# A change to a kernel

A Trainium2 kernel in Tile. Each change is traced through the code before it is run; then its result is given, and at the end why.

## The inputs

From the reference program:

~~~python
kernel_name = 'mk_prb_d1_jaxref_r4_eb16c9'
_drawn_inputs = setup_inputs
def setup_inputs(seed: int=0):
    np.random.seed(seed)
    _w = jnp.asarray
    def _L0_attn_setup():
        import jax, jax.numpy as jnp
        import numpy as np
        D_MODEL = 256
        STATE_DIM = 64
        BATCH = 4
        SEQ_LEN = 1024
        key = jax.random.key(seed)
        k_u, k_B, k_C = jax.random.split(key, 3)
        u = jax.random.normal(k_u, (BATCH, SEQ_LEN, D_MODEL), dtype=jnp.float32)
        log_lambda = jnp.linspace(2.94, 4.6, STATE_DIM, dtype=jnp.float32)
        B_w = jax.random.normal(k_B, (STATE_DIM, D_MODEL), dtype=jnp.float32) / np.sqrt(D_MODEL)
        C_w = jax.random.normal(k_C, (D_MODEL, STATE_DIM), dtype=jnp.float32) / np.sqrt(STATE_DIM)
        D = jnp.ones((D_MODEL,), dtype=jnp.float32)
        return {'u': u, 'log_lambda': log_lambda, 'B_w': B_w, 'C_w': C_w, 'D': D}
    _L0_attn_in = _L0_attn_setup()
    def _L0_ffn_setup():
        import jax, jax.numpy as jnp
        import numpy as np
        B, S, D, E, F = (4, 512, 256, 8, 1024)
        MIN_CAPACITY = 4
        def _make_waff():
            g = D // E
            scale = E / D
            w = np.zeros((E, D), np.float32)
            for i in range(E):
                w[i, i * g:(i + 1) * g] = scale
            return jnp.asarray(w)
        key = jax.random.key(seed)
        ks = jax.random.split(key, 6)
        inputs = jax.random.normal(ks[0], (B, S, D), dtype=jnp.float32)
        W1 = jax.random.normal(ks[1], (E, D, F), dtype=jnp.float32) * (1.0 / np.sqrt(D))
        b1 = jnp.zeros((E, F), dtype=jnp.float32)
        W2 = jax.random.normal(ks[2], (E, F, D), dtype=jnp.float32) * (1.0 / np.sqrt(F))
        b2 = jnp.zeros((E, D), dtype=jnp.float32)
        return {'inputs': inputs, 'waff': _make_waff(), 'W1': W1, 'b1': b1, 'W2': W2, 'b2': b2, 'affinity_threshold': jnp.float32(0.5)}
    _L0_ffn_in = _L0_ffn_setup()
    _d = {'L0_attn_u': _L0_attn_in['u'], 'L0_attn_log_lambda': _L0_attn_in['log_lambda'], 'L0_attn_B_w': _L0_attn_in['B_w'], 'L0_attn_C_w': _L0_attn_in['C_w'], 'L0_attn_D': _L0_attn_in['D'], 'L0_ffn_waff': _L0_ffn_in['waff'], 'L0_ffn_W1': _L0_ffn_in['W1'], 'L0_ffn_b1': _L0_ffn_in['b1'], 'L0_ffn_W2': _L0_ffn_in['W2'], 'L0_ffn_b2': _L0_ffn_in['b2'], 'L0_ffn_affinity_threshold': _L0_ffn_in['affinity_threshold']}
    _x0 = _d['L0_attn_u']
    _d['L0_attn_u'] = jax.random.normal(jax.random.fold_in(jax.random.key(seed), 1), (16, 512, 256), dtype=_x0.dtype)
    del _x0
    return _d
def setup_inputs(seed=0):
    import zlib
    import numpy as np
    out = dict(_drawn_inputs(seed))
    spreads = {'L0_attn_D': (1.0, 0.2), 'L0_ffn_b1': (0.0, 0.302), 'L0_ffn_b2': (0.0, 0.1)}
    factors = {}
    for name, (base, spread) in spreads.items():
        noise = np.random.default_rng([zlib.crc32(name.encode()), seed]).standard_normal(out[name].shape)
        drawn = base * np.exp(spread * noise) if base else spread * noise
        out[name] = jnp.asarray(drawn.astype(out[name].dtype))
    for name, factor in factors.items():
        out[name] = (out[name] * factor).astype(out[name].dtype)
    return out
~~~

## The kernel

This version passes the check below. Parts that the changes do not touch are left out, as marked.

~~~python
from contextlib import ExitStack
import concourse.bass as bass
import concourse.tile as tile
from concourse import mybir
from concourse._compat import with_exitstack
from concourse.masks import make_identity
F32 = mybir.dt.float32
BF16 = mybir.dt.bfloat16
I32 = mybir.dt.int32
AF = mybir.ActivationFunctionType
ALU = mybir.AluOpType
AX = mybir.AxisListType
P = 128
B, S, D = 16, 512, 256
NS = 64
NE = 8
NF = 1024
NC = S // P
NT = B * NC
NTOK = B * S
ND = D // P
NFC = NF // P
HB = B // 2
HT = NT // 2
HTOK = NTOK // 2
PAIR = 2 * P
NP1 = 9
NP2 = (NTOK - NP1 * PAIR) // PAIR
NSING = (NTOK - NP1 * PAIR + NE * (P - 1)) // P - 2 * NP2
NG2 = NP2 + NSING
NSELDOM = 2
NHI1 = 2 * NP1
NHI2 = 2 * NP2 + NSING
WROW = ND * NF + NFC * D + NFC
NST = 4
ROW = NST + D
FAR = 16384.0
BIG = 8192.0
LN_EPS = 1e-5
AFF_EPS = 1e-9
MIN_CAPACITY = 4.0
CH = 8
# ... lines 43 to 58 left out
):
    nc = tc.nc
    PSUM = bass.MemoryType.PSUM
    dram = ctx.enter_context(tc.tile_pool(name="dram", bufs=1, space=bass.MemoryType.DRAM))
    row_d = dram.tile([NTOK, ROW], F32, name="row_d")
    st_d = dram.tile([HTOK, NST], F32, name="st_d")
    z_d = dram.tile([NE, D], F32, name="z_d")
    x_rows = xp.rearrange("q p (k d) -> (q p k) d", d=D)
    const = ctx.enter_context(tc.tile_pool(name="const", bufs=1))
    wpool = ctx.enter_context(tc.tile_pool(name="wpool", bufs=3))
    xsp = ctx.enter_context(tc.tile_pool(name="xs", bufs=3))
    hid = ctx.enter_context(tc.tile_pool(name="hid", bufs=2))
    held = ctx.enter_context(tc.tile_pool(name="held", bufs=NP1))
    ps_x = ctx.enter_context(tc.tile_pool(name="ps_x", bufs=1, space=PSUM))
    ps_h = ctx.enter_context(tc.tile_pool(name="ps_h", bufs=2, space=PSUM))
    ps_o = ctx.enter_context(tc.tile_pool(name="ps_o", bufs=1, space=PSUM))
    ps_f = ctx.enter_context(tc.tile_pool(name="ps_f", bufs=1, space=PSUM))
    ps_m = ctx.enter_context(tc.tile_pool(name="ps_m", bufs=1, space=PSUM))
    front_pools = ExitStack()
    fcon = front_pools.enter_context(tc.tile_pool(name="fcon", bufs=1))
    ident = const.tile([P, P], F32, name="ident")
    make_identity(nc, ident)
    ones = const.tile([P, P], F32, name="ones")
    nc.gpsimd.memset(ones, 1.0)
    wcat = fcon.tile([P, ND, NS + NE], F32, name="wcat")
    cw_sb = fcon.tile([P, D], F32, name="cw_sb")
    d_sb = const.tile([P, D], F32, name="d_sb")
    lam = const.tile([P, 1], F32, name="lam")
    thr_sb = const.tile([P, 1], F32, name="thr_sb")
    b1_sb = const.tile([P, NE, NFC], F32, name="b1_sb")
    b2_sb = const.tile([NE, D], F32, name="b2_sb")
    nc.scalar.dma_start(out=wcat[:, :, :NS], in_=bwT.rearrange("(dc p) n -> p dc n", p=P))
    nc.scalar.dma_start(out=wcat[:, :, NS:], in_=waffT.rearrange("(dc p) e -> p dc e", p=P))
    for h in range(2):
        nc.scalar.dma_start(out=lam[h * NS : (h + 1) * NS, :], in_=log_lambda.unsqueeze(1))
        nc.scalar.dma_start(out=cw_sb[h * NS : (h + 1) * NS, :], in_=cwT)
    nc.scalar.dma_start(out=d_sb, in_=dskip.partition_broadcast(P))
    nc.scalar.dma_start(out=thr_sb, in_=thr.partition_broadcast(P))
    nc.scalar.dma_start(out=b1_sb, in_=b1.rearrange("p (e c) -> p e c", e=NE))
    nc.scalar.dma_start(out=b2_sb, in_=b2)
    def iota(pattern, name, mult=0, base=0, dt=F32):
        t = const.tile([P] + [n for _, n in pattern], dt, name=name)
        nc.gpsimd.iota(t, pattern, base=base, channel_multiplier=mult, allow_small_or_imprecise_dtypes=True)
        return t
    nc.scalar.activation(lam, lam, AF.Exp, scale=-1.0)
    nc.vector.tensor_scalar_add(lam, lam, 1.0)
    nc.vector.reciprocal(lam, lam)
    ones_s = const.tile([P, S], F32, name="ones_s")
    nc.vector.memset(ones_s, 1.0)
    lam_all = fcon.tile([P, S], F32, name="lam_all")
    nc.vector.tensor_scalar(lam_all, ones_s, lam, None, ALU.mult)
    wide = fcon.tile([P, 2, ND, P], F32, name="wide")
    nc.vector.memset(wide, 0.0)
    wmean = fcon.tile([P, NS + NE], F32, name="wmean")
    wn = const.tile([P, NE], F32, name="wn")
    with tc.tile_pool(name="ps_w", bufs=1, space=PSUM) as ps_w:
        pw = ps_w.tile([P, 2, NS + NE], F32, name="pw")
        for dc in range(ND):
            nc.tensor.matmul(out=pw[:, 0, :], lhsT=ones, rhs=wcat[:, dc, :], start=(dc == 0), stop=(dc == ND - 1))
        nc.vector.tensor_scalar(wmean, pw[:, 0, :], -1.0 / D, None, ALU.mult)
        for dc in range(ND):
            nc.vector.tensor_add(wide[:, 0, dc, 0 : NS + NE], wcat[:, dc, :], wmean)
            nc.vector.tensor_add(wide[:, 1, dc, NS : 2 * NS], wcat[:, dc, :NS], wmean[:, :NS])
            nc.vector.tensor_add(wide[:, 1, dc, 0:NE], wcat[:, dc, NS:], wmean[:, NS:])
        wsq = fcon.tile([P, ND, NE], F32, name="wsq")
        nc.vector.tensor_mul(wsq, wcat[:, :, NS:], wcat[:, :, NS:])
        for dc in range(ND):
            nc.tensor.matmul(out=pw[:, 1, :NE], lhsT=ones, rhs=wsq[:, dc, :], start=(dc == 0), stop=(dc == ND - 1))
        wss = const.tile([P, NE], F32, name="wss")
        nc.vector.tensor_copy(wss, pw[:, 1, :NE])
        wr = const.tile([P, NE], F32, name="wr")
# ... lines 130 to 139 left out
    ones_b = const.tile([P, P], BF16, name="ones_b")
    nc.vector.tensor_copy(ones_b, ones)
    tri = const.tile([P, P], BF16, name="tri")
    nc.gpsimd.affine_select(
        out=tri, in_=ones_b, compare_op=ALU.is_gt, fill=0.0, base=0, pattern=[[1, P]], channel_multiplier=-1
    )
    vals = const.tile([P, 2, HT, 2], BF16, name="vals")
    u_i = iota([[1, NC], [NC, 2]], "u_i", mult=2 * NC, dt=I32)
    v_i = iota([[0, 1]], "v_i", mult=1, dt=I32)
    v_t = iota([[HB * NC // 2, 2], [0, NC], [NC, HB // 2], [0, 2]], "v_t", base=1)
    v_f = const.tile([P, 1], F32, name="v_f")
    nc.vector.tensor_single_scalar(u_i, u_i, 255, ALU.bitwise_and)
# ... lines 152 to 154 left out
    vals6 = vals.rearrange("p h (c q s) k -> p h c q s k", c=NC, s=2)
    for hf in range(2):
        nc.vector.tensor_copy(vals6[:, hf, :, :, :, 0], u_i.unsqueeze(2).to_broadcast([P, NC, HB // 2, 2]))
        nc.vector.tensor_scalar(vals6[:, hf, :, :, :, 1], v_t[:, hf], v_f, None, ALU.add)
    mvr = const.tile([P, B, NC, NST], F32, name="mvr")
    eps4 = const.tile([P, 1], F32, name="eps4")
    nc.vector.memset(eps4, 0.25 * LN_EPS)
    half = const.tile([P, 1], F32, name="half")
    nc.vector.memset(half, 0.5)
    one = const.tile([P, 1], F32, name="one")
    nc.vector.memset(one, 1.0)
    numr = const.tile([P, S], F32, name="numr")
    aff = const.tile([P, 2, NC, HB, NE], F32, name="aff")
    disp = const.tile([P, 2, HT, NE], BF16, name="disp")
    rank = const.tile([P, 2, NE, HT], F32, name="rank")
    base1 = const.tile([P, NE], F32, name="base1")
    lo1 = const.tile([P, NT, P], BF16, name="lo1")
    pt1 = const.tile([P, HT, 2, NHI1], BF16, name="pt1")
    lo = const.tile([P, 2, HT], F32, name="lo")
    n1 = const.tile([P, NE], F32, name="n1")
    p1 = const.tile([P, NE], F32, name="p1")
    inv1 = const.tile([P, NHI1], I32, name="inv1")
    out1 = const.tile([P, NHI1], I32, name="out1")
    inv_g = const.tile([P, NHI2], I32, name="inv_g")
    inv_s = const.tile([P, NHI2], I32, name="inv_s")
    gei1 = const.tile([P, NP1], I32, name="gei1")
    gei2 = const.tile([P, NG2], I32, name="gei2")
    singles = const.tile([P, 1], I32, name="singles")
    mslot1 = const.tile([P, NHI1], F32, name="mslot1")
    mslot2 = const.tile([P, NHI2], F32, name="mslot2")
    call = const.tile([P, D], F32, name="call")
    lead = [0.0]
    def pe(work):
        lead[0] += work
    def dve(work):
        lead[0] -= work
    NQ = B // 2
    xts, x4s, burs, hTs, halfs, prss, rows_out = {}, {}, {}, {}, {}, {}, {}
    def load_x(q, x4=None):
        for h in range(2):
            t = x4[h] if x4 else fx.tile([P, NC, D], F32, name="x4", bufs=4)
            nc.sync.dma_start(out=t, in_=xp[q].rearrange("p (h c d) -> p h c d", h=2, c=NC)[:, h])
            x4s[q, h] = t
    def load_xt(q, xt2=None):
        xts[q] = xt2 or fx.tile([P, 2, ND, S], F32, name="xt2", bufs=2)
        nc.sync.dma_start(out=xts[q], in_=xt[q].rearrange("p (h dc s) -> p h dc s", h=2, dc=ND))
    def project(q, parts=(0, 1)):
        if 0 in parts:
            burs[q] = held.tile([P, S], F32, name="bur", tag="y")
        bur = burs[q]
        for h in parts:
            pb = (ps_f, ps_m)[h].tile([P, S], F32, name="pb", tag="fm"[h])
            pe(1.9)
            m = P if h else NS + NE
            for dc in range(ND):
                nc.tensor.matmul(
                    out=pb[:m, :],
                    lhsT=wide[:, h, dc, :m],
                    rhs=xts[q][:, h, dc, :],
                    start=(dc == 0),
                    stop=(dc == ND - 1),
                )
            rows = slice(h * NS, (h + 1) * NS)
            nrow = (1 - h) * NS
            npart = fin.tile([P, S], F32, name="npart", bufs=3)
            nc.scalar.copy(npart[nrow : nrow + NE, :], pb[nrow : nrow + NE, :])
            k = 2 * q + h
            queue = nc.gpsimd if q < NQ // 2 else nc.scalar
            queue.dma_start(out=numr[k * NE : (k + 1) * NE, :], in_=npart[nrow : nrow + NE, :])
            nc.scalar.copy(bur[rows, :], pb[rows, :])
    def moments(q, parts=(0, 1)):
        for h in parts:
            st = fin.tile([P, NC, 6], F32, name="st", bufs=2)
            for c in range(NC):
                nc.vector.bn_stats(out=st[:, c, :], in_=x4s[q, h][:, c, :])
            for c in range(NC):
                nc.vector.bn_aggr(out=mvr[:, 2 * q + h, c, 0:2], in_=st[:, c, :])
            dve(1.8)
    def roots(q):
        r0 = fin.tile([P, 2, NC], F32, name="r0", bufs=4)
        r2 = fin.tile([P, 2, NC], F32, name="r2", bufs=4)
        var = mvr[:, 2 * q : 2 * (q + 1), :, 1]
        nc.vector.tensor_scalar(r2, var, 0.25, 0.25 * LN_EPS, ALU.mult, ALU.add)
        sd = mvr[:, 2 * q : 2 * (q + 1), :, 3]
        if q >= NQ // 2:
            root = half.unsqueeze(1).to_broadcast([P, 2, NC])
            nc.gpsimd.tensor_tensor(r0, r2, root, ALU.pow)
            r3 = fin.tile([P, 2, NC], F32, name="r3", bufs=2)
            nc.gpsimd.tensor_scalar_max(r3, var, 1e-30)
            nc.gpsimd.tensor_tensor(sd, r3, root, ALU.pow)
        else:
            nc.scalar.activation(r0, var, AF.Sqrt, scale=0.25, bias=eps4)
            nc.scalar.activation(sd, var, AF.Sqrt)
        halfs[q] = r0, r2
    def inverses(q):
        r0, r2 = halfs[q]
        r1 = fin.tile([P, 2, NC], F32, name="r1", bufs=2)
        nc.vector.reciprocal(r1, r0)
        nc.vector.tensor_mul(r1, r1, r2)
        nc.vector.tensor_add(r1, r1, r0)
        nc.vector.reciprocal(mvr[:, 2 * q : 2 * (q + 1), :, 2], r1)
        if q < NQ // 2:
            nc.gpsimd.dma_start(
                out=st_d[2 * q * S : 2 * (q + 1) * S, :].rearrange("(p t) k -> p (t k)", p=P),
                in_=mvr[:, 2 * q : 2 * (q + 1), :, :].rearrange("p b c k -> p (b c k)"),
            )
    def scaled(q, bank=None, tag="f"):
        prs = (bank or ps_f).tile([P, NC, P], F32, name="prs", tag=tag)
        pe(1.1)
        for c in range(NC):
            for h in range(2):
                nc.tensor.matmul(
                    out=prs[h * NS : (h + 1) * NS, c, :],
                    lhsT=mvr[:, 2 * q + h, c, 2:3].to_broadcast([P, NS]),
                    rhs=ident,
                    start=True,
                    stop=True,
                )
        prss[q] = prs
    def recur(q):
        dve(2.4)
        nc.vector.tensor_mul(burs[q], burs[q], prss[q].rearrange("n c p -> n (c p)"))
        hT = hTs[q] = fin.tile([P, S], F32, name="hT", bufs=3)
        nc.vector.tensor_tensor_scan(
            out=hT, data0=lam_all, data1=burs[q], initial=0.0, op0=ALU.mult, op1=ALU.add
        )
    def outputs(q, parts=(0, 1)):
        hTc = hTs[q].rearrange("n (c p) -> n c p", c=NC)
        if 0 in parts:
            rows_out[q] = fin.tile([P, 2, NC, ROW], F32, name="yrow", bufs=2)
            nc.scalar.copy(rows_out[q][:, :, :, 0:NST], mvr[:, 2 * q : 2 * (q + 1), :, :])
        for c2 in parts:
            pe(1.5)
            py = [ps_y.tile([P, 2, D], F32, name=f"py{h}") for h in range(2)]
            for k in range(2):
                c = 2 * c2 + k
                for h in range(2):
                    rows = slice(h * NS, (h + 1) * NS)
                    nc.tensor.matmul(
                        out=py[h][:, k, :], lhsT=hTc[rows, c, :], rhs=cw_sb[rows, :], start=True, stop=True
                    )
            for h in range(2):
                nc.scalar.copy(rows_out[q][:, h, 2 * c2 : 2 * c2 + 2, NST:], py[h])
        if 1 in parts:
            nc.scalar.dma_start(
                out=row_d[2 * q * S : 2 * (q + 1) * S, :].rearrange("(p t) d -> p (t d)", p=P),
                in_=rows_out[q].rearrange("p h c d -> p (h c d)"),
            )
    def urgent():
        return tc.high_priority()
    def small(pool, name, n=NE):
        return pool.tile([P, n], F32, name=name)
    def shifted(pool, name, v, add, bits):
        i = pool.tile([P, NE], I32, name=f"{name}_i")
        r = small(pool, name)
        nc.vector.tensor_scalar(i, v, float(add), None, ALU.add)
        nc.vector.tensor_single_scalar(i, i, bits, ALU.logical_shift_right)
        nc.vector.tensor_copy(r, i)
        return r
    def summed(pool, name, v):
        r = small(pool, name)
        nc.vector.tensor_tensor_scan(
            out=r, data0=ones_s[:, :NE], data1=v, initial=0.0, op0=ALU.mult, op1=ALU.add
        )
        return r
    known = {}
    def ranks(hf, rt, banks, tags):
        shape = [P, NC, HB]
        full = [P, HT, NE]
        def stat(k):
            return mvr[:, hf * HB : (hf + 1) * HB, :, k].rearrange("p b c -> p c b")
        xi = rt.tile(shape, F32, name="xi")
        nc.vector.tensor_scalar_max(xi, stat(3), 1e-30)
# ... lines 328 to 332 left out
        den = rt.tile(full, F32, name="den", tag="den")
        nc.vector.tensor_tensor(
            den,
            xi.rearrange("p c b -> p (c b)").unsqueeze(2).to_broadcast(full),
            wn.unsqueeze(1).to_broadcast(full),
            ALU.mult,
        )
        nc.vector.tensor_scalar_add(den, den, AFF_EPS)
        yield 1.2
        nc.vector.reciprocal(den, den)
        yield 1.8
        nc.vector.tensor_tensor(
            den.rearrange("p (c b) e -> p c b e", c=NC),
            den.rearrange("p (c b) e -> p c b e", c=NC),
            stat(2).unsqueeze(3).to_broadcast([P, NC, HB, NE]),
            ALU.mult,
        )
        yield 0.5
        pn = banks[0].tile([P, NC, HB * NE], F32, name="pn", tag=tags[0])
        rows = slice(hf * HB * NE, (hf + 1) * HB * NE)
        numc = numr.rearrange("k (c p) -> k c p", c=NC)
        for c in range(NC):
            nc.tensor.transpose(pn[:, c, :], numc[rows, c, :], ident[rows, rows])
        yield None
        aff3 = aff[:, hf].rearrange("p c b e -> p (c b) e")
        nc.vector.tensor_tensor(aff3, den, pn.rearrange("p c (b e) -> p (c b) e", e=NE), ALU.mult)
        if hf:
            known["affinities"] = True
        best = rt.tile([P, HT], F32, name="best")
        bneg = rt.tile(full, F32, name="bneg", tag="bneg")
        nc.vector.tensor_reduce(best, aff3, AX.X, ALU.max)
        yield 1.0
        e_neg3 = iota_e.unsqueeze(1).to_broadcast(full)
        nc.vector.tensor_tensor(bneg, aff3, best.unsqueeze(2).to_broadcast(full), ALU.is_equal)
        nc.vector.tensor_mul(bneg, bneg, e_neg3)
        yield 1.0
        nc.vector.tensor_reduce(best, bneg, AX.X, ALU.min)
        nc.vector.tensor_tensor(disp[:, hf], best.unsqueeze(2).to_broadcast(full), e_neg3, ALU.is_equal)
        yield 1.0
        yield None
        by_e = disp[:, hf].rearrange("p t e -> p e t")
        pr = banks[1].tile([P, 2, NE, HT], F32, name="pp", tag=tags[1])
        nc.tensor.matmul(out=pr[:, 1], lhsT=ones_b, rhs=by_e, start=True, stop=True)
        nc.tensor.matmul(out=pr[:, 0], lhsT=tri, rhs=by_e, start=True, stop=True)
        yield None
        run = rt.tile([P, NE, HT], F32, name="run")
# ... lines 379 to 386 left out
        ex = rt.tile([P, NE, HT], F32, name="ex")
        nc.vector.tensor_sub(ex, run, pr[:, 1])
        yield 1.2
        first = small(rt, "first")
        count = small(rt, "count")
        nc.vector.tensor_copy(first, ex[:, :, 0])
        nc.vector.tensor_sub(count, run[:, :, HT - 1], first)
        nc.vector.tensor_add(rank[:, hf], ex, pr[:, 0])
        yield 0.9
        return first, count
    def experts_of(rt, tag, g_e, ge_i, ends):
        for g0, n, end in ends:
            ge = rt.tile([P, n, NE], F32, name=f"ge{tag}{g0}")
            nc.vector.tensor_tensor(
                ge,
                end.unsqueeze(1).to_broadcast([P, n, NE]),
                iota_g[:, :n].unsqueeze(2).to_broadcast([P, n, NE]),
                ALU.is_le,
            )
            nc.vector.tensor_reduce(g_e[:, g0 : g0 + n], ge, AX.X, ALU.add)
        nc.vector.tensor_scalar_min(ge_i, g_e, float(NE - 1))
    def halves(rt, tag, slot, n):
        s_i = rt.tile([P, n], I32, name=f"s_i{tag}")
        hi = rt.tile([P, n], F32, name=f"hi{tag}")
        nc.vector.tensor_copy(s_i, slot)
        nc.vector.tensor_single_scalar(s_i, s_i, 7, ALU.logical_shift_right)
        nc.vector.tensor_copy(hi, s_i)
        return hi
    def low_rows_act(hf, t0):
        rows = lo1[:, hf * HT + t0 : hf * HT + t0 + CH, :]
        for t in range(CH):
            nc.scalar.activation(rows[:, t, :], iota_lo, AF.Abs, scale=-1.0, bias=lo[:, hf, t0 + t : t0 + t + 1])
        nc.scalar.activation(rows, rows, AF.Relu, scale=-1.0, bias=one)
    def low_rows(hf, t0):
        nc.vector.tensor_tensor(
            lo1[:, hf * HT + t0 : hf * HT + t0 + CH, :],
            iota_lo.unsqueeze(1).to_broadcast([P, CH, P]),
            lo[:, hf, t0 : t0 + CH].unsqueeze(2).to_broadcast([P, CH, P]),
            ALU.is_equal,
        )
    def tokens(rt, tag, row, row_i, n):
        k_i = rt.tile([P, n], I32, name=f"k_i{tag}")
        p_i = rt.tile([P, n], I32, name=f"p_i{tag}")
        k = rt.tile([P, n], F32, name=f"k{tag}")
        p = rt.tile([P, n], F32, name=f"p{tag}")
# ... lines 432 to 434 left out
        nc.vector.tensor_copy(k, k_i)
        nc.vector.tensor_copy(p, p_i)
        nc.vector.scalar_tensor_tensor(out=k, in0=k, scalar=float(P - 1), in1=row, op0=ALU.mult, op1=ALU.add)
        nc.vector.scalar_tensor_tensor(out=k, in0=p, scalar=-7.0, in1=k, op0=ALU.mult, op1=ALU.add)
        return k
    def first_routing(rt):
        first, count = yield from ranks(0, rt, (ps_h, ps_h), ("ph", "ph"))
        avail = shifted(rt, "avail", count, 0, 8)
        a_end = summed(rt, "a_end", avail)
        room = small(rt, "room")
        before = small(rt, "before")
        nc.vector.tensor_sub(before, a_end, avail)
        nc.vector.tensor_scalar(room, before, -1.0, float(NP1), ALU.mult, ALU.add)
# ... lines 448 to 452 left out
        nc.vector.scalar_tensor_tensor(
            out=off, in0=before, scalar=float(PAIR), in1=first, op0=ALU.mult, op1=ALU.subtract
        )
        nc.vector.tensor_add(lim, before, p1)
        nc.vector.tensor_scalar_mul(lim, lim, float(PAIR))
        shape = [P, NE, HT]
        slot = rt.tile(shape, F32, name="slot1")
        far = rt.tile(shape, F32, name="far1")
# ... lines 461 to 464 left out
        pos = rt.tile([P, HT], F32, name="pos1")
# ... lines 466 to 471 left out
        eq = rt.tile([P, HT, NHI1], BF16, name="eq1")
# ... lines 473 to 477 left out
        )
        for k in range(2):
            nc.vector.tensor_tensor(
                pt1[:, :, k, :], eq, vals[:, 0, :, k].unsqueeze(2).to_broadcast([P, HT, NHI1]), ALU.mult
            )
        pv = ps_o.tile([P, 2, NHI1], F32, name="pv1", tag="po")
        for t0 in range(0, HT, CH):
            if t0 < HT - CH:
                low_rows(0, t0)
            for t in range(t0, t0 + CH):
                nc.tensor.matmul(
                    out=pv.rearrange("p k h -> p (k h)"),
                    lhsT=lo1[:, t, :],
# ... lines 491 to 496 left out
        nc.vector.tensor_tensor(inv1, token, pv[:, 0, :], ALU.add)
        nc.vector.tensor_copy(n1, count)
        nc.vector.tensor_copy(base1, first)
        yield 0.0
    def second_routing(rt, pt2, ps):
        first, count = yield from ranks(1, rt, (ps, ps), ("m", "m"))
        took = small(rt, "took")
        nc.vector.tensor_scalar_mul(took, p1, float(PAIR))
        left = small(rt, "left")
        nc.vector.tensor_add(left, n1, count)
        nc.vector.tensor_sub(left, left, took)
        q_e = shifted(rt, "q_e", left, P - 1, 8)
# ... lines 509 to 545 left out
        nc.vector.tensor_sub(jump, jump, lim)
        offs = [small(rt, f"off2{hf}") for hf in range(2)]
        nc.vector.tensor_sub(took, bound, took)
        nc.vector.tensor_sub(offs[0], took, base1)
        nc.vector.tensor_sub(offs[1], took, first)
        nc.vector.tensor_add(offs[1], offs[1], n1)
        yield 1.8
# ... lines 553 to 555 left out
        pos = rt.tile([P, 2, HT], F32, name="pos2")
        for hf in range(2):
            shape = [P, NE, HT]
            def over(v):
                return v.unsqueeze(2).to_broadcast(shape)
            slot = rt.tile(shape, F32, name="slot2", tag="den")
            far = rt.tile(shape, F32, name="far2", tag="bneg")
            nc.vector.tensor_tensor(slot, rank[:, hf], over(offs[hf]), ALU.add)
            nc.vector.tensor_tensor(far, slot, over(bound), ALU.is_lt)
            yield 0.9
# ... lines 566 to 570 left out
            yield 0.9
            nc.vector.tensor_mul(slot, slot, disp[:, hf].rearrange("p t e -> p e t"))
            nc.vector.tensor_reduce(pos[:, hf], slot.rearrange("p e t -> p t e"), AX.X, ALU.add)
            yield 1.3
        pos2 = pos.rearrange("p h t -> p (h t)")
# ... lines 576 to 581 left out
        pv = ps.tile([P, 2, NHI2], F32, name="pv2", tag="m")
        def numbers(t0):
            for t in range(t0, t0 + CH):
                nc.tensor.matmul(
                    out=pv.rearrange("p k h -> p (k h)"),
                    lhsT=lo1[:, t, :],
                    rhs=pt2[:, t].rearrange("p k h -> p (k h)"),
                    start=(t == 0),
                    stop=(t == NT - 1),
                )
        for t0 in range(0, NT, CH):
            ts = slice(t0, t0 + CH)
            eq = rt.tile([P, CH, NHI2], BF16, name="eq2", tag="mp", bufs=2)
# ... lines 595 to 628 left out
    def bias_shares(zp):
        gb = zp.tile([P, NE * (NFC * NE + 1)], F32, name="gb", bufs=1)
# ... lines 631 to 636 left out
        fold = zp.tile([P, NE], F32, name="fold", bufs=1)
        nc.vector.tensor_add(fold, ident[:, 0:NE], ident[:, 32 : 32 + NE])
        nc.vector.tensor_add(fold, fold, ident[:, 64 : 64 + NE])
        crow = zp.tile([P, D], F32, name="crow", bufs=1)
        nc.vector.memset(crow, 0.0)
        pz = ps_f.tile([P, 2, D], F32, name="pz", tag="f")
        w2 = {}
        def load_w2(i):
            e, c = divmod(4 * i, NFC)
            w2[i] = zp.tile([P, 4, D], F32, name="w2s", bufs=2)
            k = ND * NF + c * D
            nc.sync.dma_start(
                out=w2[i], in_=w[e * P : (e + 1) * P, k : k + 4 * D].rearrange("p (c d) -> p c d", c=4)
            )
        def products(i):
            for c in range(4):
                m = 4 * i + c
                j = m % 3
                e = m // NFC
                nc.tensor.matmul(
                    out=pz[32 * j : 32 * j + NE, 0, :],
                    lhsT=gb[:, m * NE + 0 : (m + 1) * NE],
                    rhs=w2[i][:, c, :],
                    start=(m < 3),
                    stop=(m >= NE * NFC - 3),
                )
        def shares():
            for j in range(3):
                nc.scalar.copy(crow[32 * j : 32 * j + NE, :], pz[32 * j : 32 * j + NE, 0, :])
            pca = ps_f.tile([P, 2, D], F32, name="pca", tag="f")
            nc.tensor.matmul(out=pca[:, 0, :], lhsT=ones, rhs=crow, start=True, stop=False)
            nc.tensor.matmul(out=pca[:, 0, :], lhsT=ones[:NE, :], rhs=b2_sb, start=False, stop=True)
            nc.tensor.matmul(out=pca[:NE, 1, :], lhsT=fold, rhs=crow, start=True, stop=True)
            nc.scalar.copy(call, pca[:, 0, :])
            z8 = zp.tile([NE, D], F32, name="z8", bufs=1)
            nc.scalar.copy(z8, pca[:NE, 1, :])
            nc.scalar.dma_start(out=z_d, in_=z8)
        return load_w2, products, shares
    def behind(transfer, event):
        if event is not None:
            tc.add_manual_dep(
                transfer.ins,
                event.ins.name,
                mybir.DependencyInfo(mybir.DependencyClass.Sync, mybir.DependencyReason.DATA),
                reason="begun where the queues have room",
            )
    def gather(t, src, idx, event=None):
        begun = nc.gpsimd.indirect_dma_start(
            out=t, out_offset=None, in_=src, in_offset=bass.IndirectOffsetOnAxis(ap=idx, axis=0)
        )
        behind(begun, event)
    def expert(g, gei):
        return nc.sync.value_load(gei[0:1, g : g + 1], min_val=0, max_val=NE - 1)
    def weights(e, event=None):
        ws = wpool.tile([P, WROW], F32, name="ws", tag="ws")
        behind(nc.sync.dma_start(out=ws, in_=w[bass.ds(e * P, P), :]), event)
        return ws
    def bias_row(e):
        zb = fp.tile([P, D], F32, name="zb", bufs=3)
        nc.sync.dma_start(out=zb, in_=z_d[bass.ds(e, 1), :].to_broadcast([P, D]))
        return zb
    def turned(xn, n, px_pool):
        px = px_pool.tile([P, ND, PAIR], F32, name="px", tag="px")
        for dc in range(ND):
            for s in range(n):
                nc.tensor.transpose(px[:, dc, s * P : (s + 1) * P], xn[:, s, dc * P : (dc + 1) * P], ident)
        xsT = hid.tile([P, ND, PAIR], F32, name="xsT")
        pe(0.35 * n)
        dve(0.1 + 0.3 * n)
        return xsT, nc.vector.tensor_copy(xsT[:, :, : n * P], px[:, :, : n * P])
    def hidden(ws, xsT, n, po_pool, between):
# ... lines 708 to 711 left out
        hs = hid.tile([P, NFC, PAIR], F32, name="hs", tag="hs")
        for c2 in range(NFC // 2):
            ph = ps_h.tile([P, 2, PAIR], F32, name="ph", tag="ph")
# ... lines 715 to 730 left out
        po = po_pool.tile([P, 2, D], F32, name="po", tag="po")
# ... lines 732 to 744 left out
    def rows_of(src_x, src_row, inv, k0, n, events, stats_only=False):
        if stats_only:
            xs = xsp.tile([P, 2, D], F32, name="xs")
            yr = xsp.tile([P, 2, NST], F32, name="st")
        else:
            xs = fp.tile([P, 2, D], F32, name="sums", bufs=7)
            yr = fp.tile([P, 2, ROW], F32, name="yr", bufs=4)
        def get(what):
            for s in range(n):
                k = slice(k0 + s, k0 + s + 1)
                event = events[what] if s == 0 else None
                if what == 0:
                    gather(xs[:, s, :], src_x, inv[:, k], event)
                elif stats_only:
                    gather(yr[:, s, :], st_d, inv[:, k], event)
                else:
                    gather(yr[:, s, :], src_row, inv[:, k], event)
        return xs, yr, get
    def normal(xs, st, n):
        xn = xsp.tile([P, 2, D], F32, name="xn", bufs=2)
        dve(0.45 * n)
        for s in range(n):
            event = nc.vector.tensor_scalar(
                xn[:, s, :], xs[:, s, :], st[:, s, 0:1], st[:, s, 2:3], ALU.subtract, ALU.mult
            )
        return xn, event
    def rests(xs, yr, xn, n):
        v = fp.tile([P, 2, D], F32, name="v", tag="v")
        dve(0.2 + 1.2 * n)
        def over(t):
            return t.unsqueeze(1).to_broadcast([P, n, D])
        r = xs[:, :n, :]
        nc.vector.tensor_add(r, r, yr[:, :n, NST:])
        nc.vector.tensor_tensor(v[:, :n, :], xn[:, :n, :], over(d_sb), ALU.mult)
        nc.vector.tensor_add(r, r, v[:, :n, :])
        nc.vector.tensor_tensor(r, r, over(call), ALU.add)
    def finish(zb, y, r, inv, mslot, k0, n):
        v = fp.tile([P, 2, D], F32, name="w", tag="v")
# ... lines 783 to 801 left out
    def capacity(mk):
        while "affinities" not in known:
            yield None
        affc = mk.tile([P, NC, P], F32, name="affc", tag="affc")
# ... lines 806 to 814 left out
        pa = ps_f.tile([P, S], F32, name="pa", tag="f")
        for c in range(NC):
            nc.tensor.transpose(pa[:, c * P : (c + 1) * P], affc[:, c, :], ident)
        row = known["row"] = mk.tile([P, S], F32, name="row")
# ... lines 819 to 821 left out
        pm = ps_f.tile([P, 1], F32, name="pm", tag="f")
# ... lines 823 to 832 left out
        cap_i = mk.tile([P, 1], I32, name="cap_i")
# ... lines 834 to 837 left out
        above = small(mk, "above", 1)
# ... lines 839 to 843 left out
    def capacity_mask(mk, pt2):
# ... lines 845 to 847 left out
        junk = mk.tile([P, S], F32, name="junk")
        cnt = mk.tile([P, 1], F32, name="cnt")
        plus = mk.tile([P, 1], F32, name="plus")
        sgn = mk.tile([P, 1], F32, name="sgn")
        kth = mk.tile([P, 1], F32, name="kth")
        tmp1 = mk.tile([P, 1], F32, name="tmp1")
# ... lines 854 to 862 left out
        srow = mk.tile([P, S], F32, name="srow", tag="srow")
        nc.vector.tensor_scalar(srow, row, sgn, None, ALU.mult)
        found = mk.tile([P, 1], I32, name="found")
        cand = mk.tile([P, 1], I32, name="cand")
        take = mk.tile([P, 1], I32, name="take")
# ... lines 868 to 877 left out
        least = mk.tile([P, 1], F32, name="least")
        nc.vector.tensor_mul(least, found.bitcast(F32), sgn)
        sel = mk.tile([P, S], F32, name="sel")
# ... lines 881 to 883 left out
        tie = mk.tile([P, S], F32, name="tie", tag="affc")
# ... lines 885 to 899 left out
        ps_s = ps_m.tile([P, S], F32, name="ps_s", tag="m")
# ... lines 901 to 904 left out
        own = mk.tile([P, 2, NC, HB * NE], F32, name="own", tag="srow")
# ... lines 906 to 912 left out
        mtok = mk.tile([P, NT], F32, name="mtok")
        nc.vector.tensor_reduce(mtok, own.rearrange("p h c (b e) -> p (h c b) e", e=NE), AX.X, ALU.add)
        yield 0.8
        for tag, pt, nt, nhi, mslot in (("1", pt1, HT, NHI1, mslot1), ("2", pt2, NT, NHI2, mslot2)):
            pk = ps_m.tile([P, nhi], F32, name=f"pk{tag}", tag="m")
            def held_back(t0, mp):
                for t in range(t0, t0 + CH):
                    nc.tensor.matmul(
                        out=pk, lhsT=lo1[:, t, :], rhs=mp[:, t - t0, :], start=(t == 0), stop=(t == nt - 1)
                    )
            mps = {}
            for t0 in range(0, nt, CH):
                ts = slice(t0, t0 + CH)
                mp = mps[t0] = mk.tile([P, CH, nhi], BF16, name="mp", tag="mp", bufs=2)
                nc.vector.tensor_tensor(
# ... lines 928 to 937 left out
    PE, DVE, ACT, POOL, SP = (e.engine for e in (nc.tensor, nc.vector, nc.scalar, nc.gpsimd, nc.sync))
    HQ = NQ // 2
# ... lines 940 to 947 left out
    AHEAD = 3
    EARLY = 4
    wss, rows, xns, xsTs, zbs, held_y = {}, {}, {}, {}, {}, {}
    events = {}
    def span(i):
        g = order[i] - NP1
        return (2 * i, 2) if g < 0 else (2 * g, 2) if g < NP2 else (NP2 + g, 1)
    def gathered(i, what, event):
        if i >= steps:
            return
        if what == 0:
            two = [None, None]
            if i < NP1:
                rows[i] = (*rows_of(x_rows, row_d[:HTOK, :], inv1, *span(i), two, stats_only=True), two)
            else:
                rows[i] = (*rows_of(x_rows, row_d, inv_g, *span(i), two), two)
        rows[i][3][what] = event
        rows[i][2](what)
    def normed(i):
        if i < steps:
            with urgent():
                xns[i], events[i, "xn"] = normal(*rows[i][:2], span(i)[1])
    def summed_up(i):
        if NP1 <= i < steps:
            rests(*rows[i][:2], xns[i], span(i)[1])
    def turn(i, pool):
        if i < steps:
            with urgent():
                xsTs[i], events[i, "xsT"] = turned(xns[i], span(i)[1], pool)
    def fetched(i, event=None):
        if i < NP1:
            wss[i] = weights(expert(i, gei1), event)
        elif i < steps:
            wss[i] = weights(expert(order[i] - NP1, gei2), event)
    def keep(i, po):
        held_y[i] = held.tile([P, 2, D], F32, name="y", tag="y")
        nc.scalar.copy(held_y[i], po)
    dealt = []
    def fill():
        waiting = []
        while lead[0] > 0 and len(waiting) < len(dealt):
            for work in dealt:
                if work not in waiting:
                    break
            done = next(work, "end")
            if done == "end":
                dealt.remove(work)
            elif done is None:
                waiting.append(work)
            else:
                dve(done)
        lead[0] = min(lead[0], 0.0)
    def drained():
        while dealt:
            lead[0] = 1.0
            fill()
    front_x = ExitStack()
    with front_pools:
        fin = front_pools.enter_context(tc.tile_pool(name="fin", bufs=2))
        ps_y = front_pools.enter_context(tc.tile_pool(name="ps_y", bufs=1, space=PSUM))
        with tc.manual_schedule(engines={PE, DVE, ACT, POOL, SP}):
            fx = front_x.enter_context(tc.tile_pool(name="fx", bufs=2, side="right"))
            rt1 = front_x.enter_context(tc.tile_pool(name="rt1", bufs=1, side="right"))
            early = [wpool.tile([P, WROW], F32, name="early", tag="ws") for j in range(2)]
            x_late = wpool.tile([P, WROW], F32, name="x_late", tag="ws")
            def quarter(t, k):
                return t[:, k * NC * D : (k + 1) * NC * D].rearrange("p (c d) -> p c d", c=NC)
            for q in range(HQ):
                n = 2 * ND * S
                load_x(q)
                load_xt(
                    q,
                    early[q // 2][:, q % 2 * n : (q % 2 + 1) * n].rearrange("p (h dc s) -> p h dc s", h=2, dc=ND),
                )
            for q in range(HQ, HQ + 2):
                load_x(q)
                load_xt(q)
            xt_late = [hid.tile([P, 2, ND, S], F32, name="xt_late", tag="hs") for j in range(2)]
            load_x(HQ + 2, [quarter(x_late, k) for k in (0, 1)])
            load_xt(HQ + 2, xt_late[0])
            moments(0)
            roots(0)
            project(0)
            moments(1)
            roots(1)
            inverses(0)
            project(1)
            scaled(0)
            moments(2)
            roots(2)
            inverses(1)
            recur(0)
            project(2)
            moments(3)
            roots(3)
            inverses(2)
            inverses(3)
            project(3)
            outputs(0)
            routing = first_routing(rt1)
            for meanwhile in (
                lambda: None,
                lambda: project(HQ, (0,)),
                lambda: (project(HQ, (1,)), scaled(1, ps_x, "px"), project(HQ + 1)),
            ):
                while next(routing) is not None:
                    pass
                meanwhile()
            for _ in routing:
                pass
            fetched(0)
            load_x(HQ + 3, [quarter(x_late, k) for k in (2, 3)])
            load_xt(HQ + 3, xt_late[1])
            gathered(0, 0, None)
            gathered(0, 1, None)
            recur(1)
            scaled(2, ps_h, "ph")
            scaled(3, ps_h, "ph")
            recur(2)
            recur(3)
            project(HQ + 2)
            moments(HQ, (0,))
            normed(0)
            turn(0, ps_x)
            fetched(1, events[0, "xn"])
            gathered(1, 0, events[0, "xn"])
            gathered(1, 1, events[0, "xsT"])
            moments(HQ, (1,))
            roots(HQ)
            normed(1)
            moments(HQ + 1)
            lead[0] = 0.0
            left_out = {
                (0, 0): [(1, 0)],
                (0, 1): [(1, 1)],
                (0, 2): [(2, 0)],
                (0, 3): [(2, 1)],
# ... lines 1085 to 1099 left out
            for i in range(EARLY):
                def between(stage, event):
                    if i == 0 and stage in (1, 3):
                        gathered(2, stage // 2, event)
                    if stage in ((4, 5) if i == 0 else (1, 3)):
                        gathered(i + AHEAD, int(stage in (3, 5)), event)
                    if stage == (3 if i == 0 else 1):
                        turn(i + 1, ps_x)
                    for q, part in left_out.get((i, stage), ()):
                        if part is None:
                            scaled(q)
                            recur(q)
                        else:
                            outputs(q, (part,))
                    if i == 0 and stage == 2:
                        roots(HQ + 1)
                    if i == 0 and stage == 5:
                        project(HQ + 3)
                po = hidden(wss[i], xsTs[i], 2, ps_o, between)
                fetched(i + 2)
                keep(i, po)
                if i == 0:
                    moments(HQ + 2)
                    roots(HQ + 2)
                    moments(HQ + 3)
                    roots(HQ + 3)
                    normed(2)
                    for q in range(HQ, HQ + 4):
                        inverses(q)
                    front_x.close()
                    mk = ctx.enter_context(tc.tile_pool(name="mk", bufs=1, side="right", reuse_waits="tile"))
                    pt2 = mk.tile([P, NT, 2, NHI2], BF16, name="pt2")
                    dealt += [capacity(mk), second_routing(mk, pt2, ps_m), capacity_mask(mk, pt2)]
                else:
                    normed(i + 2)
    with (
        tc.tile_pool(name="fp", bufs=2, reuse_waits="tile") as fp,
        tc.tile_pool(name="ps_x2", bufs=1, space=PSUM) as ps_x2,
        tc.tile_pool(name="ps_o2", bufs=1, space=PSUM) as ps_o2,
    ):
        pieces = NE * NFC // 4
        NW = 4
        held_rows = {}
        with tc.manual_schedule(engines={PE, DVE, POOL, SP}):
# ... lines 1144 to 1146 left out
            for i in range(EARLY, steps):
                j, turn_of = divmod(i - NP1 - 1, 3)
                if not 0 <= j < NP1:
                    turn_of = None
                if i == NP1:
# ... lines 1152 to 1156 left out
                if i > NP1:
                    finish(zbs[i - 1], po, rows[i - 1][0], inv_s, mslot2, *span(i - 1))
                n = span(i)[1]
                def between(stage, event):
                    if stage == 1:
                        gathered(i + AHEAD, 0, event)
                        turn(i + 1, (ps_x, ps_x2)[i % 2])
                    if stage == 3:
                        gathered(i + AHEAD, 1, event)
# ... lines 1166 to 1170 left out
                    if stage in (0, 2, 4, 5) and k < pieces:
                        products(k)
                        pe(1.1)
                        if k + 2 < pieces:
                            load_w2(k + 2)
                po = hidden(wss[i], xsTs[i], n, (ps_o, ps_o2)[i % 2], between)
                fetched(i + 2)
                if NW * (i + 1 - EARLY) == pieces:
# ... lines 1179 to 1208 left out
def kernel(**inputs):
# ... lines 1210 to 1212 left out
    def flat(name):
        return _np.asarray(inputs[name])
# ... lines 1215 to 1233 left out
    for name, a in given.items():
        a = _np.ascontiguousarray(a)
        arrays[f"in_{name}_dram"] = a
        args.append(
            nc.dram_tensor(f"in_{name}_dram", a.shape, mybir.dt.from_np(a.dtype), kind="ExternalInput").ap()
        )
    out = nc.dram_tensor("out_0_dram", (NTOK, D), F32, kind="ExternalOutput").ap()
# ... lines 1241 to 1245 left out
~~~

## The check

Each version is built for the chip and then run in the instruction-level simulator with its race detector on. The run must end, and the outputs must be finite and agree with the reference within bounds. A version can fail by a data race, a semaphore race, a deadlock, NaN or inf, wrong values, a read of memory that it has not written, or a refusal by the build. The simulator fills memory that was never written with NaN and refuses most reads of bytes that still belong to an earlier tile. Tile gives a tile its slot at its first write; tiles of one tag take their slots in the order in which the code first writes them, while other ready work may be reordered; a deadlock over slots is found when the kernel is built.

## Change 1, to the kernel above

~~~diff
--- before.py
+++ after.py
@@ -189,6 +189,7 @@
     def dve(work):
         lead[0] -= work
     NQ = B // 2
+    known, nparts = {}, {}
     xts, x4s, burs, hTs, halfs, prss, rows_out = {}, {}, {}, {}, {}, {}, {}
     def load_x(q, x4=None):
         for h in range(2):
@@ -201,6 +202,7 @@
     def project(q, parts=(0, 1)):
         if 0 in parts:
             burs[q] = held.tile([P, S], F32, name="bur", tag="y")
+            nparts[q] = fin.tile([P, S], F32, name="npart", bufs=3)
         bur = burs[q]
         for h in parts:
             pb = (ps_f, ps_m)[h].tile([P, S], F32, name="pb", tag="fm"[h])
@@ -216,12 +218,21 @@
                 )
             rows = slice(h * NS, (h + 1) * NS)
             nrow = (1 - h) * NS
-            npart = fin.tile([P, S], F32, name="npart", bufs=3)
+            npart = nparts[q]
             nc.scalar.copy(npart[nrow : nrow + NE, :], pb[nrow : nrow + NE, :])
             k = 2 * q + h
-            queue = nc.gpsimd if q < NQ // 2 else nc.scalar
-            queue.dma_start(out=numr[k * NE : (k + 1) * NE, :], in_=npart[nrow : nrow + NE, :])
+            if q >= NQ // 2:
+                nc.scalar.dma_start(out=numr[k * NE : (k + 1) * NE, :], in_=npart[nrow : nrow + NE, :])
             nc.scalar.copy(bur[rows, :], pb[rows, :])
+    def products_of(q):
+        if "pn" not in known:
+            known["pn"] = [ps_h.tile([P, NC, HB // 2, NE], F32, name=f"pn{h}", tag="ph") for h in range(2)]
+        for h in range(2):
+            rows = slice((1 - h) * NS, (1 - h) * NS + NE)
+            for c in range(NC):
+                nc.tensor.transpose(
+                    known["pn"][h][:, c, q, :], nparts[q][rows, c * P : (c + 1) * P], ident[rows, rows]
+                )
     def moments(q, parts=(0, 1)):
         for h in parts:
             st = fin.tile([P, NC, 6], F32, name="st", bufs=2)
@@ -317,7 +328,6 @@
             out=r, data0=ones_s[:, :NE], data1=v, initial=0.0, op0=ALU.mult, op1=ALU.add
         )
         return r
-    known = {}
     def ranks(hf, rt, banks, tags):
         shape = [P, NC, HB]
         full = [P, HT, NE]
@@ -348,14 +358,24 @@
             ALU.mult,
         )
         yield 0.5
-        pn = banks[0].tile([P, NC, HB * NE], F32, name="pn", tag=tags[0])
-        rows = slice(hf * HB * NE, (hf + 1) * HB * NE)
-        numc = numr.rearrange("k (c p) -> k c p", c=NC)
-        for c in range(NC):
-            nc.tensor.transpose(pn[:, c, :], numc[rows, c, :], ident[rows, rows])
+        if hf:
+            pn = banks[0].tile([P, NC, HB * NE], F32, name="pn", tag=tags[0])
+            rows = slice(hf * HB * NE, (hf + 1) * HB * NE)
+            numc = numr.rearrange("k (c p) -> k c p", c=NC)
+            for c in range(NC):
+                nc.tensor.transpose(pn[:, c, :], numc[rows, c, :], ident[rows, rows])
         yield None
         aff3 = aff[:, hf].rearrange("p c b e -> p (c b) e")
-        nc.vector.tensor_tensor(aff3, den, pn.rearrange("p c (b e) -> p (c b) e", e=NE), ALU.mult)
+        if hf:
+            nc.vector.tensor_tensor(aff3, den, pn.rearrange("p c (b e) -> p (c b) e", e=NE), ALU.mult)
+        else:
+            for h in range(2):
+                nc.vector.tensor_tensor(
+                    aff[:, hf].rearrange("p c (q h) e -> p c q h e", h=2)[:, :, :, h],
+                    den.rearrange("p (c q h) e -> p c q h e", c=NC, h=2)[:, :, :, h],
+                    known["pn"][h],
+                    ALU.mult,
+                )
         if hf:
             known["affinities"] = True
         best = rt.tile([P, HT], F32, name="best")
@@ -438,7 +458,7 @@
         nc.vector.scalar_tensor_tensor(out=k, in0=p, scalar=-7.0, in1=k, op0=ALU.mult, op1=ALU.add)
         return k
     def first_routing(rt):
-        first, count = yield from ranks(0, rt, (ps_h, ps_h), ("ph", "ph"))
+        first, count = yield from ranks(0, rt, (None, ps_o), (None, "po"))
         avail = shifted(rt, "avail", count, 0, 8)
         a_end = summed(rt, "a_end", avail)
         room = small(rt, "room")
@@ -481,6 +501,7 @@
                 pt1[:, :, k, :], eq, vals[:, 0, :, k].unsqueeze(2).to_broadcast([P, HT, NHI1]), ALU.mult
             )
         pv = ps_o.tile([P, 2, NHI1], F32, name="pv1", tag="po")
+        yield None
         for t0 in range(0, HT, CH):
             if t0 < HT - CH:
                 low_rows(0, t0)
@@ -1012,13 +1033,13 @@
             x_late = wpool.tile([P, WROW], F32, name="x_late", tag="ws")
             def quarter(t, k):
                 return t[:, k * NC * D : (k + 1) * NC * D].rearrange("p (c d) -> p c d", c=NC)
-            for q in range(HQ):
-                n = 2 * ND * S
-                load_x(q)
-                load_xt(
-                    q,
-                    early[q // 2][:, q % 2 * n : (q % 2 + 1) * n].rearrange("p (h dc s) -> p h dc s", h=2, dc=ND),
-                )
+            n = 2 * ND * S
+            for what, q in ((0, 0), (1, 0), (0, 1), (0, 2), (1, 1), (0, 3), (1, 2), (1, 3)):
+                if what == 0:
+                    load_x(q)
+                else:
+                    view = early[q // 2][:, q % 2 * n : (q % 2 + 1) * n]
+                    load_xt(q, view.rearrange("p (h dc s) -> p h dc s", h=2, dc=ND))
             for q in range(HQ, HQ + 2):
                 load_x(q)
                 load_xt(q)
@@ -1031,24 +1052,30 @@
             moments(1)
             roots(1)
             inverses(0)
-            project(1)
-            scaled(0)
             moments(2)
             roots(2)
             inverses(1)
-            recur(0)
-            project(2)
+            project(1, (0,))
+            products_of(0)
+            project(1, (1,))
+            scaled(0, ps_x, "px")
             moments(3)
             roots(3)
             inverses(2)
             inverses(3)
-            project(3)
-            outputs(0)
+            project(2, (0,))
+            products_of(1)
+            project(2, (1,))
+            project(3, (0,))
+            products_of(2)
+            project(3, (1,))
+            products_of(3)
             routing = first_routing(rt1)
             for meanwhile in (
+                lambda: project(HQ, (0,)),
                 lambda: None,
-                lambda: project(HQ, (0,)),
-                lambda: (project(HQ, (1,)), scaled(1, ps_x, "px"), project(HQ + 1)),
+                lambda: (project(HQ, (1,)), recur(0), outputs(0), scaled(1, ps_x, "px"), project(HQ + 1)),
+                lambda: project(HQ + 2),
             ):
                 while next(routing) is not None:
                     pass
@@ -1065,17 +1092,16 @@
             scaled(3, ps_h, "ph")
             recur(2)
             recur(3)
-            project(HQ + 2)
             moments(HQ, (0,))
             normed(0)
             turn(0, ps_x)
-            fetched(1, events[0, "xn"])
             gathered(1, 0, events[0, "xn"])
             gathered(1, 1, events[0, "xsT"])
+            fetched(1, events[0, "xsT"])
             moments(HQ, (1,))
             roots(HQ)
+            moments(HQ + 1)
             normed(1)
-            moments(HQ + 1)
             lead[0] = 0.0
             left_out = {
                 (0, 0): [(1, 0)],
~~~

### Trace

1. The hunks, in order.
- `known` moves up; new dict `nparts`.
- `project`: one `npart` per q (pool `fin`, `bufs=3`) instead of one per half.
- `project`: the DMA into `numr` remains only for q >= 4. New `products_of`: PE transposes of `npart` into `pn0`, `pn1` (pool `ps_h`, tag "ph", 2 slots).
- Old `known = {}` removed.
- `ranks`: hf=0 multiplies `den` by `pn0`/`pn1`; hf=1 unchanged.
- `first_routing`: `pp` moves from `ps_h` "ph" to `ps_o` "po".
- New `yield None` after `pv1` is declared.
- Loads reordered.
- Front schedule reordered; `scaled(0)` moves to `ps_x` "px"; `recur(0)`, `outputs(0)`, `project(6)` move into the routing lambdas.
- `fetched(1)` follows `events[0, "xsT"]`; `moments(5)` precedes `normed(1)`.

2. `npart` contents. NS=64, NE=8. h=0: `nrow`=64, ACT writes partitions 64..71. h=1: `nrow`=0, partitions 0..7. The ranges are disjoint within one tile. `products_of` reads `rows` = 64:72 for h=0 and 0:8 for h=1, exactly those. Is either read issued before its write? `products_of(0)` follows `project(0)`; `products_of(1)` follows `project(1,(1,))`; `products_of(2)` follows `project(2,(1,))`; `products_of(3)` follows `project(3,(1,))`. Both halves are written each time.

3. Legality of the transposes. Input [8,128] fp32 in SBUF starting at partition 64 or 0; `ident[rows, rows]` is [8,8] at the same start; output `pn[h][:, c, q, :]` is [128,8] fp32 in PSUM. The Trainium skill, "TensorE: Matmul & The Clock Gate", puts row tile positions at 0/32/64/96, taken from the operands' start partition; 64 and 0 qualify. Each `pn` holds 4·4·8·4 = 512 B per partition, inside one bank. h=0 and h=1 are different row tiles. The Trainium skill, "PSUM — Partial Sum Buffer", warns that different row tiles must not write one bank together. `pn0` takes only row tile 64, `pn1` only row tile 0, and they are two live tiles in separate slots, so the banks differ. Each transpose writes its own columns once, at element offset c·32+q·8, and accumulates nothing; a cleared written-bit leaves earlier data readable. q=0..3, c=0..3 cover all 128 columns.

4. Index mapping. Old: `numr` row k·8+e, k=2q+h, so `pn[p,c,b·8+e]` with b=2q+h. New: `aff` viewed "(q h)" with h fastest gives b=2q+h; `den` "(c q h)" matches its "(c b)" layout. Example: b=5 is q=2, h=1, source `nparts[2][0:8, c·128+p]`, the same data as old `numr` rows 40..47. Shapes are [128,4,4,8] on all three operands, three free dims, one PSUM input. `numr` rows 0..63 are now unwritten. The hf=1 read is `rows` = 64:128, written by q=4..7 (k=8..15). The left-out parts of `ranks` and `capacity` are not visible; the printed lines show no other reader of `numr`.

5. `npart` slots (3). First writes come in order q=0..7. `npart3` needs `npart0`'s slot, freed by `products_of(0)`, issued earlier. `npart4` (first lambda) needs `products_of(1)` done; `npart5` needs `products_of(2)`; `npart6` needs `products_of(3)`; `npart7` needs the two DMAs of q=4, issued by the third lambda. Every release precedes its taker, and the tile count per q has halved.

6. Generator stops. `ranks` has three printed `yield None`; the fourth is new. Lines 461–477 and 491–496 are left out. Stop 1: `project(4,(0,))`. Stop 2: nothing. Stop 3, after the `pp` matmuls: `project(4,(1,))`, `recur(0)`, `outputs(0)`, `scaled(1)`, `project(5)`. Stop 4: `project(6)`. Four stops, four lambdas.

7. PSUM tags.
- "ph": `pn0`, `pn1` fill both slots; the DVE products after stop 1 free them. Next takers are `scaled(2)`, `scaled(3)`, after routing ends. `pp` no longer competes.
- "po" (1 slot): `pp` is [128,2,8,32] fp32 = 2048 B, one bank, equal to `po` [128,2,256] = 2048 B, so the pool does not grow. `pv1` follows; `pp`'s last printed reader, `tensor_add(rank[:, hf], ex, pr[:, 0])`, is issued before `low_rows` and the `pv1` matmuls.
- "px" (1 slot): `prs0` 2048 B, read by `recur(0)`, which precedes `scaled(1)` in the tuple; `prs1` is read by `recur(1)`, before `turn(0)`. No other "px" writer lies between.
- "f", "m": each `pb` is evacuated by ACT copies within its own call.

8. Tag "y" (9 slots). `bur0`..`bur6` are seven tiles by stop 4, `bur0` already freed by `recur(0)`. `bur7` and `keep(0)` come later, after `recur(1..3)`. Live count never exceeds 9. `hT` (3 slots): `hT0` is freed by `outputs(0)` before `hT3` is written.

9. SP queue under the manual schedule. Order: x0 (2 tiles), xt0, x1, x2, xt1, x3, xt2, xt3, x4, xt4, x5, xt5. `x4` has 4 slots. x2 waits for `moments(0)`, which needs only x0. x3 waits for `moments(1)`, x4 for `moments(2)`, x5 for `moments(3)`. Does any of these need a load behind the waiter? DVE runs `moments(0..2)` interleaved with `inverses(0)`, `inverses(1)`, which need ACT `roots`. ACT order: roots0, `project(0)` copies (xt0, third load), roots1, roots2, `project(1)` copies (xt1, behind x2 only), roots3. `moments(3)` needs x3, issued once `moments(1)` ends. Every dependence points backwards in all queues. xt4, xt5 take two fresh `xt2` slots; `project(6)` reads `xt_late[0]`, loaded before `moments(0)` is traced.

10. Tag "ws" (3 slots): `early0`, `early1`, `x_late`, first written in that order (xt0, xt2, then x6). `fetched(0)` takes `early0`'s slot after `project(1)`; `fetched(1)` takes `early1`'s after `project(3)`. `events[0,"xsT"]` is set by `turn(0)`, issued before. `expert(0, gei1)` reads `gei1`, written within routing, whose lines are partly left out.

11. Statistics. `ranks(0)` reads `mvr` columns 2, 3 for b=0..7: `inverses(0..3)` and `roots(0..3)` precede it. `outputs(0)` copies `mvr[:,0:2]`, complete by then. `r0`/`r2` (4 slots): roots4 follows inverses0; unchanged afterwards. `moments(5)` touches `x4` and `mvr[:,10:12]`; `normed(1)` touches gathered tiles, so the swap is neutral. The removed GpSimd DMAs carried waits on `npart` and `numr`; the `st_d` DMAs remain, tracked against the gathers.

12. PE neighbours. `products_of(0)` sits between `project(1,(0,))` (bank "f") and `project(1,(1,))` (bank "m"); `scaled(0)` writes "px". All banks are distinct from the two "ph" banks. At stop 3 PE's `scaled(1)` waits on DVE `recur(0)`, which needs only `bur0` and `prs0`, both finished earlier.

13. Weighing. No printed line yields an unwritten read, a slot cycle, a wrong index or extra space. The riskiest new access is the pair of transpose streams from row tiles 64 and 0; it is closed by `known["pn"] = [ps_h.tile(...) for h in range(2)]`, one bank per row tile. Residual risks, in order: a build refusal of the 8-row transpose or its sliced output, a slot cycle through left-out lines, a bank conflict. The version is expected to pass.

Verdict before the run: it passes the check (chance of passing: 74 in 100).

### Result

The version passed the check. It also gave the right result on a Trainium2 chip.

## Why change 1 passed

A near version deadlocked:

~~~text
DeadlockException: Deadlock detected!
Tile pb_424 (needed by I-425, InstMatmult from kernel.py::211) is waiting for a slot of tag 'f' of pool 'ps_f' (bufs=1); all of that tag's slots are held by prs_379.
If the tiles on a line above must be live at the same time, raise bufs= for their tag or give some of them another tag.
  line 1261, in kernel: with tile.TileContext(nc) as tc:
~~~

From that version to this one (the hunks that bear on the fault; 8 others are left out):

~~~diff
--- before.py
+++ after.py
@@ -1053,5 +1059,5 @@
             products_of(0)
             project(1, (1,))
-            scaled(0)
+            scaled(0, ps_x, "px")
             moments(3)
             roots(3)
~~~

The change most easily breaks on a single-slot PSUM tag, because it postpones `recur(0)` into the third routing lambda. `recur(0)` is the only reader of `prss[0]`, so that tile holds its slot until then. The rule comes from the code and the message: with `bufs=1`, a tile's last reader must not depend on work queued behind the next tile of the tag.

The near version called `scaled(0)`, which defaults to `ps_f`, tag "f". `project(2, (0,))` then needs tag "f" for its `pb`. The message shows this: `pb_424` waits for "f", held by `prs_379`, likely those two tiles. PE is under `tc.manual_schedule`, so it stalls there. `recur(0)` sits on DVE behind the routing products, which need `products_of(1)`, `products_of(2)` and `products_of(3)`, queued on PE behind the stalled matmul. Tile found this while building, so no program existed.

`scaled(0, ps_x, "px")` keeps this version right: no other "px" tile is written before `recur(0)`, and the tuple issues `recur(0)` before `scaled(1, ps_x, "px")`. In the original kernel `scaled(0)` also used "f", protected by `recur(0)` standing before `project(2)`.

The separate `pn0` and `pn1` banks follow the Trainium skill, "PSUM — Partial Sum Buffer": different row tiles must not write one bank together. That hazard was not run.

The trace in hindsight. The forecast was right. Step 7 decided it: its "px" line shows `recur(0)` preceding `scaled(1)` with no writer between, and its "f" line finds only `pb` tiles there. Step 13 ranked the row-tile transposes as the riskiest access; the near run points instead at the slot held by `prs`.

Step 5 misplaces one DMA in "the two DMAs of q=4, issued by the third lambda": the first lambda, `project(HQ, (0,))`, issues the h=0 DMA, and the third issues only the h=1 DMA. Both precede `project(HQ + 3)`, so the step's conclusion stands.

Steps 4, 6 and 10 rested on left-out lines: other readers of `numr`, the count of stops, the writer of `gei1`. The simulator pass and the correct chip result show that these caused no fault, and that the 8-row transpose is legal.

To carry over. When a change postpones the reader of a tile in a `bufs=1` PSUM tag under a manual schedule, list every tile of that tag first written before the reader's new place, and check that the reader does not depend on work queued behind one of them.
